# A change to a kernel

A Trainium2 kernel in Tile. Each change is traced through the code before it is run; then its result is given, and at the end why.

## The inputs

From the reference program:

~~~python
kernel_name = 'mk_conv_attn_hybrid_d2_conv_nchw256_2a61af'
~~~

The reference program's inputs, by name, type and shape:

~~~text
x: float32 [8, 256, 32, 32]
L0_conv_norm1_w: float32 [256]
L0_conv_norm1_b: float32 [256]
L0_conv_norm2_w: float32 [256]
L0_conv_norm2_b: float32 [256]
L0_conv_gamma1: float32 [256, 1, 1]
L0_conv_gamma2: float32 [256, 1, 1]
L0_conv_qkv_w: float32 [512, 256]
L0_conv_qkv_g: float32 [512]
L0_conv_qkv_b: float32 [512]
L0_conv_qkv_m: float32 [512]
L0_conv_qkv_v: float32 [512]
L0_conv_pe_w: float32 [256, 1, 3, 3]
L0_conv_pe_g: float32 [256]
L0_conv_pe_b: float32 [256]
L0_conv_pe_m: float32 [256]
L0_conv_pe_v: float32 [256]
L0_conv_proj_w: float32 [256, 256]
L0_conv_proj_g: float32 [256]
L0_conv_proj_b: float32 [256]
L0_conv_proj_m: float32 [256]
L0_conv_proj_v: float32 [256]
L0_conv_pi_w: float32 [1024, 256]
L0_conv_dw_w: float32 [1024, 1, 3, 3]
L0_conv_fft_p: float32 [256, 1, 1, 8, 5]
L0_conv_po_w: float32 [256, 512]
L1_attn_WQ: float32 [256, 256]
L1_attn_WK: float32 [256, 256]
L1_attn_WV: float32 [256, 256]
L1_ffn_Wr: float32 [256, 8]
L1_ffn_br: float32 [8]
L1_ffn_W1: float32 [8, 256, 256]
L1_ffn_b1: float32 [8, 256]
L1_ffn_g1: float32 [8, 256]
L1_ffn_be1: float32 [8, 256]
L1_ffn_m1: float32 [8, 256]
L1_ffn_v1: float32 [8, 256]
L1_ffn_W2: float32 [8, 256, 256]
L1_ffn_b2: float32 [8, 256]
L1_ffn_g2: float32 [8, 256]
L1_ffn_be2: float32 [8, 256]
L1_ffn_m2: float32 [8, 256]
L1_ffn_v2: float32 [8, 256]
L1_ffn_Wo: float32 [8, 256, 256]
L1_ffn_bo: float32 [8, 256]
~~~

## The kernel

This version passes the check below. Parts that the changes do not touch are left out, as marked.

~~~python
# ... lines 1 to 5 stand in the diff
from concourse.masks import make_identity
from concourse._compat import with_exitstack
F32 = mybir.dt.float32
F32R = mybir.dt.float32r
BF16 = mybir.dt.bfloat16
AF = mybir.ActivationFunctionType
ALU = mybir.AluOpType
AX = mybir.AxisListType
PSUM = bass.MemoryType.PSUM
DRAM = bass.MemoryType.DRAM
P = 128
B, C, H, W = 8, 256, 32, 32
N = H * W
HALF = 512
KC = C // P
NH, KD, HD = 4, 32, 64
HID = 2 * C
NE = 8
PS = 8
NT = N // P
QC = 256
# ... lines 27 to 97 left out
):
# ... lines 99 to 101 left out
    const = ctx.enter_context(tc.tile_pool(name="const", bufs=1))
    dram = ctx.enter_context(tc.tile_pool(name="dram", bufs=1, space=DRAM))
    small = ctx.enter_context(tc.tile_pool(name="small", bufs=4))
# ... lines 105 to 121 left out
    def bn_fold(g, b, m, v, eps, name, extra=None):
# ... lines 123 to 125 left out
        nc.scalar.activation(s, cols(v), AF.Sqrt, bias=eps)
# ... lines 127 to 136 left out
    def transpose_rows(p, width, pT, q0, ps_t):
        nj = width // P
        for j0 in range(0, nj, 4):
            jn = min(4, nj - j0)
            tp = ps_t.tile([P, 4, P], F32, tag="tp", name="tp")
            for j in range(jn):
                nc.tensor.transpose(tp[:, j, :], p[:, (j0 + j) * P : (j0 + j + 1) * P], ident)
            nc.scalar.copy(pT[:, j0 : j0 + jn, q0 : q0 + P], tp[:, :jn, :])
    at_d = dram.tile([P, KC, C], F32, name="at_d")
    t_d = [dram.tile([P, KC, N], F32, tag=f"td{b}", name=f"td{b}") for b in range(B)]
    def layer0_shifted():
        with ExitStack() as l0:
            wpool = l0.enter_context(tc.tile_pool(name="w0g", bufs=1))
            one = l0.enter_context(tc.tile_pool(name="one0g", bufs=1))
            two = l0.enter_context(tc.tile_pool(name="two0g", bufs=2))
            ps_s = l0.enter_context(tc.tile_pool(name="ps_s0g", bufs=2, space=PSUM))
            ps_t = l0.enter_context(tc.tile_pool(name="ps_t0g", bufs=2, space=PSUM))
            ps_m = l0.enter_context(tc.tile_pool(name="ps_m0g", bufs=2, space=PSUM))
# ... lines 155 to 176 left out
            with tc.tile_pool(name="fsetg", bufs=1) as fset:
# ... lines 178 to 201 left out
            def dwconv(dst, p, wname, g):
                d3 = dst.rearrange("p (h w) -> p h w", w=W)
                for k in range(9):
                    src = p[:, k // 3 : k // 3 + H, k % 3 : k % 3 + W]
                    wk = col(wname, 9 * g + k)
                    if k == 0:
                        nc.vector.tensor_scalar_mul(d3, src, wk)
                    else:
                        nc.vector.scalar_tensor_tensor(d3, src, wk, d3, ALU.mult, ALU.add)
            def rms_norm(b, wname, bname):
                xn = one.tile([P, KC, N], F32, tag="xn", name="xn")
                for h in range(2):
                    hs = slice(h * HALF, (h + 1) * HALF)
# ... lines 215 to 221 left out
                    nc.scalar.activation(r, ms, AF.Sqrt, bias=eps_rms)
                    nc.vector.reciprocal(r, r)
                    for k in range(KC):
                        nc.vector.tensor_mul(xn[:, k, hs], t[b][:, k, hs], r)
                        nc.scalar.activation(
                            xn[:, k, hs], xn[:, k, hs], AF.Identity, bias=col(bname, k), scale=col(wname, k)
                        )
                return xn
            def conv1x1(ps, w, o0, src, hs):
                for k in range(KC):
                    nc.tensor.matmul(
                        ps, w[:, k, o0 : o0 + P], src[:, k, hs], start=(k == 0), stop=(k == KC - 1)
                    )
            def attention(b):
# ... lines 236 to 238 left out
                for g in range(4):
                    for h in range(2):
                        hs = slice(h * HALF, (h + 1) * HALF)
                        pq = ps_m.tile([P, HALF], F32, tag="mm", name="pq")
                        conv1x1(pq, qkvw, g * P, xn, hs)
                        dst = qk[:, g, hs] if g < 2 else o[:, g - 2, hs]
                        nc.scalar.activation(
                            dst, pq, AF.Identity, bias=qkv_o[:, g : g + 1], scale=qkv_s[:, g : g + 1]
                        )
                        if g >= 2:
                            nc.gpsimd.tensor_copy(interior(vpad[g - 2], h), dst.rearrange("p (h w) -> p h w", w=W))
                vT = one.tile([P, NT, C], F32, tag="vT", name="vT")
                for g in range(KC):
                    for j0 in range(0, NT, 4):
                        tp = ps_t.tile([P, 4, P], F32, tag="tp", name="tpv")
                        for j in range(4):
                            nc.tensor.transpose(tp[:, j, :], o[:, g, (j0 + j) * P : (j0 + j + 1) * P], ident)
                        nc.vector.tensor_copy(vT[:, j0 : j0 + 4, g * P : (g + 1) * P], tp)
                for g in range(KC):
                    dwconv(o[:, g, :], vpad[g], "pe_w", g)
                    nc.scalar.activation(
                        o[:, g, :], o[:, g, :], AF.Identity, bias=pe_o[:, g : g + 1], scale=pe_s[:, g : g + 1]
                    )
                yield
                for hd in range(NH):
                    kp = slice(hd * KD, (hd + 1) * KD)
                    vp = slice((hd % 2) * HD, (hd % 2 + 1) * HD)
                    for qc in range(N // QC):
                        pT = two.tile([P, NT, QC], F32, tag="pT", name="pT")
                        for qt in range(QC // P):
                            q0 = qc * QC + qt * P
                            s = ps_s.tile([P, N], F32, tag="s", name="s")
                            for h in range(2):
                                hs = slice(h * HALF, (h + 1) * HALF)
# ... lines 273 to 279 left out
                            nc.scalar.activation(pr, s, AF.Exp, bias=nm, accum_out=sm)
# ... lines 281 to 296 left out
                for g in range(KC):
                    for h in range(2):
                        hs = slice(h * HALF, (h + 1) * HALF)
# ... lines 300 to 302 left out
                        nc.scalar.activation(
                            a, pp, AF.Identity, bias=proj_o[:, g : g + 1], scale=proj_s[:, g : g + 1]
                        )
                        nc.gpsimd.tensor_add(t[b][:, g, hs], t[b][:, g, hs], a)
            def ffn(b):
# ... lines 308 to 311 left out
                for g in range(ng):
                    halves = []
                    for side in range(2):
                        og = side * ng + g
                        pad = hpad[side]
                        for h in range(2):
                            hs = slice(h * HALF, (h + 1) * HALF)
                            ph = ps_m.tile([P, HALF], F32, tag="mm", name="ph")
                            conv1x1(ph, piw, og * P, xn, hs)
                            nc.scalar.copy(interior(pad, h), ph.rearrange("p (h w) -> p h w", w=W))
                        dst = two.tile([P, N], F32, tag="conv", name="conv", bufs=3)
                        dwconv(dst, pad, "dw_w", og)
                        halves.append(dst.rearrange("p (n r k c) -> p k n r c", r=PS, k=2, c=W // 2))
# ... lines 325 to 330 left out
                    hid.append(act)
                for n in range(H // PS):
# ... lines 333 to 339 left out
                    nc.scalar.copy(z, pz)
# ... lines 341 to 380 left out
    keep = ctx.enter_context(tc.tile_pool(name="keep", bufs=1))
    pe, act, dve, pool = (InOrder(tc, e) for e in (nc.tensor, nc.scalar, nc.vector, nc.gpsimd))
    t = [None] * B
    with ExitStack() as l0:
        wpool = l0.enter_context(tc.tile_pool(name="w0", bufs=1))
        one = l0.enter_context(tc.tile_pool(name="one0", bufs=1))
        two = l0.enter_context(tc.tile_pool(name="two0", bufs=2))
        ps_s = l0.enter_context(tc.tile_pool(name="ps_s0", bufs=2, space=PSUM))
        ps_o = l0.enter_context(tc.tile_pool(name="ps_o0", bufs=1, space=PSUM))
        ps_m = l0.enter_context(tc.tile_pool(name="ps_m0", bufs=2, space=PSUM))
# ... lines 391 to 468 left out
        def rows(ap):
            return ap.rearrange("p (h w) -> p h w", w=W)
        def tap(dst, p, w, k):
            src = p[:, k // 3 : k // 3 + H, k % 3 : k % 3 + W]
            dve.scalar_tensor_tensor(rows(dst), src, w[:, k : k + 1], rows(dst), ALU.mult, ALU.add)
        OTHERS = (0, 1, 2, 3, 5, 6, 7, 8)
        def rms_norm(b, wname, xn, first=False):
# ... lines 476 to 485 left out
            def sums(h):
# ... lines 487 to 551 left out
        def queries_keys(b):
            att[b] = {"xn": one.tile([P, KC, N], F32, tag="xn", name="xn")}
            yield from rms_norm(b, "n1w", att[b]["xn"], b == 0)
            for g, h in ((0, 0), (1, 0), (1, 1), (0, 1)) if b == 0 else ((0, 0), (0, 1), (1, 0), (1, 1)):
# ... lines 556 to 563 left out
                bias = qkv_o[:, g : g + 1]
                act.activation(hi[:, hs], pq, AF.Identity, bias=bias)
                dve.scalar_tensor_tensor(lo[:, hs], pq, bias, hi[:, hs].bitcast(F32), ALU.add, ALU.subtract)
                if b == 0 and (g, h) == (1, 0):
                    st = att[b]["kst"] = one.tile([P, NH, N], F32R, tag="kst", name="kst")
                    for r in range(4):
                        eng, src = ((dve, hi.bitcast(F32)), (pool, lo))[r // 2]
# ... lines 571 to 577 left out
        def stack(b, parts=((0, slice(0, N)), (1, slice(0, N)))):
            for g, part in parts:
# ... lines 580 to 584 left out
                for r in range(4):
                    src = (hi, lo, hi, lo)[r] if g == 0 else (hi, hi, lo, lo)[r]
# ... lines 587 to 591 left out
        def values(b):
# ... lines 593 to 598 left out
            def take(g):
                assert b == 0 or b - 1 in conved
                bias = qkv_o[:, 2 + g : 3 + g]
# ... lines 602 to 605 left out
            def turn(g, h):
                tp = ps_m.tile([P, 4, P], F32, tag="mm", name="tpv")
# ... lines 608 to 637 left out
        def attend(b, at_once):
            qst, kst, vT = (att[b][n] for n in ("qst", "kst", "vT"))
            nj = NT
            todo, late, sums_of = [], [], {}
# ... lines 642 to 680 left out
            def products():
                c, j, pT = late.pop(0)
                if c not in sums_of:
                    sums_of[c] = (
                        ps_o.tile([P, NH // 2, QC], F32, tag="po", name="po"),
                        ps_o.tile([P, QC], F32, tag="sm", name="sums"),
                    )
                product(*sums_of[c], j, pT)
                return c if j == nj - 1 else None
            def closed(c):
                todo.extend(close(c, *sums_of.pop(c)))
            units = [(c, j) for c in range(N // QC) for j in range(nj)]
            since = 0
            while units:
# ... lines 695 to 697 left out
                for c, j in now:
# ... lines 699 to 703 left out
                    ss.append(s)
                for (c, j), s in zip(now, ss):
# ... lines 706 to 710 left out
                    late.append((c, j, pT))
# ... lines 712 to 725 left out
            att[b]["rest"] = close(done, *sums_of.pop(done))
# ... lines 727 to 731 left out
        def project(b, halves):
            for h in halves:
                hs = slice(h * HALF, (h + 1) * HALF)
                assert b in conved and spreads[b] * QC >= (h + 1) * HALF
                if h == 0:
                    both = ps_s.tile([P, KC, HALF], F32, tag="s", name="pp")
                    pps = [both[:, g, :] for g in range(KC)]
# ... lines 739 to 747 left out
        def norm2(b):
            xn2[b] = one.tile([P, KC, N], F32, tag="xn2", name="xn2")
            for n, us in enumerate(rms_norm(b, "n2w", xn2[b])):
                ready2[b] = n == 6
                yield us
        def group_tile(n):
            if n < ng:
                return two.tile([P, N], F32, tag="hid", name="x1", bufs=ng + 1)
            return two.tile([P, N], F32, tag="conv", name="conv", bufs=3)
        def open_group(b, n, pad):
            assert ready2[b]
            dst = group_tile(n)
            yield pad, dst
            for h in range(2):
                hs = slice(h * HALF, (h + 1) * HALF)
                ph = ps_m.tile([P, HALF], F32, tag="mm", name="ph")
                conv1x1(ph, piw, n * P, xn2[b], hs)
                act.activation(interior(pad, h), rows(ph), AF.Identity, bias=pi_o[:, n : n + 1])
                act.activation(dst[:, hs], ph, AF.Identity, bias=dw_o[:, n : n + 1], scale=dw_w[:, n, 4:5])
                yield
        def group_on_pe(b, n):
# ... lines 769 to 771 left out
            for h in range(2):
                hs = slice(h * HALF, (h + 1) * HALF)
                ph = ps_m.tile([P, HALF], F32, tag="mm", name="ph")
                conv1x1(ph, piw, n * P, xn2[b], hs)
                act.activation(interior(pad, h), rows(ph), AF.Identity, bias=pi_o[:, n : n + 1])
            for k in range(9):
                act.activation(diag[:, k, :], ident, AF.Copy, scale=dw_w[:, n, k : k + 1])
            yield
            dst = group_tile(n)
            r = H // 2
            for h in range(2):
# ... lines 783 to 788 left out
                act.copy(dst[:, h * HALF : (h + 1) * HALF], pc)
                if h == 1:
                    hid_of[b]["h"][n] = dst
                    complete(b)
                yield
        def hidden(b, lead, on_pe=(), alone=False):
            opening = cur = None
            on_dve = [n for n in range(2 * ng) if n not in on_pe]
            for i, us in enumerate(lead):
# ... lines 798 to 809 left out
            for m, n in enumerate(on_dve):
                pad, dst = cur
                for i, k in enumerate(OTHERS):
# ... lines 813 to 821 left out
                    tap(dst, pad, dw_w[:, n, :], k)
                    yield 1.3
                hid["h"][n] = dst
                complete(b)
        def groups_on_pe(b, groups):
            for n in groups:
                yield from group_on_pe(b, n)
        def complete(b):
# ... lines 830 to 833 left out
            gate(b)
        def gate(b):
            hid = hid_of[b]
            while len(hid["out"]) < hid["gelu"] and ng + len(hid["out"]) in hid["h"]:
                g = len(hid["out"])
                prod = two.tile([P, N], F32, tag="hid", name="hid", bufs=ng + 1)
                blocks = prod.rearrange("p (n k r c) -> p k n r c", r=PS, k=2, c=W // 2)
                a, b2 = (hid["h"][j].rearrange("p (n r k c) -> p k n r c", r=PS, k=2, c=W // 2) for j in (g, ng + g))
                for k in range(2):
                    dve.tensor_mul(blocks[:, k], a[:, k], b2[:, k])
                hid["out"].append(prod)
                if hid["alone"]:
                    mix(b, g)
        def gelu_steps(b):
            hid = hid_of[b]
            while hid["gelu"] < ng:
                h1 = hid["h"][hid["gelu"]]
                act.activation(h1, h1, AF.Gelu)
                hid["gelu"] += 1
                gate(b)
# ... lines 854 to 865 left out
        def spectrum(b):
            hid = hid_of[b]["out"]
            nb = H // PS
            def first(n):
                assert len(hid) == ng
                if b in mixed:
                    pz = mixed[b][n // 2][:, n % 2]
                    z = two.tile([P, 2, C], F32, tag="ev", name="zf", bufs=3)
                    act.copy(z, pz)
# ... lines 875 to 881 left out
                act.copy(z, pz)
                return z
            def second(z):
# ... lines 885 to 887 left out
                dve.tensor_mul(gf, pf, filt.unsqueeze(1).to_broadcast([P, 2, C]))
# ... lines 889 to 900 left out
            for n in range(nb + 2):
                if n < nb:
                    z[n] = first(n)
# ... lines 904 to 913 left out
        def weave(main, side, every, rest=True):
            for n, us in enumerate(main):
# ... lines 916 to 920 left out
            if rest:
                yield from side
        def none():
            yield from ()
        def later_on(n, steps):
            for _ in range(n):
                yield 0.0
            yield from steps
# ... lines 929 to 1001 left out
        for i, src in enumerate((wqT, wkT)):
            nc.sync.dma_start(lin[:, i], src.rearrange("(k p) o -> p k o", p=P))
        def scores_matrix():
            for i in range(2):
                tp = ps_m.tile([P, KC, KC, P], F32, tag="mm", name="tpw")
                for g in range(KC):
                    for k in range(KC):
                        pe.transpose(tp[:, g, k, :], lin[:, i, k, g * P : (g + 1) * P], ident)
                act.copy(lin[:, 2 + i], tp.rearrange("p g k d -> p g (k d)"))
                yield 0.5
            pa = ps_m.tile([P, KC, C], F32, tag="mm", name="pa")
            for g in range(KC):
                for k in range(KC):
                    pe.matmul(
                        pa[:, g, :], lin[:, 3, k, g * P : (g + 1) * P], lin[:, 2, k, :], start=(k == 0), stop=(k == KC - 1)
                    )
            act.activation(lin[:, 0], pa, AF.Copy, scale=1.0 / math.sqrt(C))
# ... lines 1019 to 1037 left out
        bad = keep.tile([1, 1], mybir.dt.int32, name="bad")
# ... lines 1039 to 1043 left out
    wm = ctx.enter_context(tc.tile_pool(name="wm", bufs=1))
    wrs = wm.tile([P, KC, NE], F32, name="wrs")
    nc.sync.dma_start(wrs, wr.rearrange("(k p) e -> p k e", p=P))
    brs = wm.tile([1, NE], F32, name="brs")
    nc.sync.dma_start(brs, br)
    wT = wm.tile([4 * NE, N], F32R, name="wT")
    w_of = []
    for e in range(NE):
        w_of.append([])
        for name in ("w1", "w2", "wo"):
            w_ = wm.tile([P, KC, C], F32, tag=f"{name}_{e}", name=f"{name}_{e}")
            w_of[e].append(w_)
    nc.vector.tensor_scalar_mul(wrs, wrs, 1.0 / B)
    sel_ = wm.tile([4 * NE, NE, P], F32, tag="tz0", name="sel_")
    nc.gpsimd.memset(sel_, 0.0)
    for half in range(2):
        nc.gpsimd.affine_select(
            out=sel_, in_=sel_, compare_op=ALU.not_equal, fill=1.0, base=-NE * half,
            pattern=[[-1, NE], [0, P]], channel_multiplier=1,
        )
# ... lines 1064 to 1077 stand in the diff
                a11, a21, a12, a22 = (w_[:, k, g * P : (g + 1) * P] for k in range(KC) for g in range(KC))
                dve.tensor_add(s_[:, 0, :], a21, a22)
                yield
                dve.tensor_sub(s_[:, 1, :], s_[:, 0, :], a11)
                yield
# ... lines 1083 to 1089 stand in the diff
        B4 = src.rearrange("p k (c n) -> p (k c) n", n=QC)
        dve.tensor_sub(T[:, 0:2, :], B4[:, 1::2, :], B4[:, 0:2, :])
        dve.tensor_add(T[:, 2, :], T[:, 1, :], B4[:, 0, :])
# ... lines 1093 to 1104 stand in the diff
        dve.tensor_reduce(gs, lg, AX.X, ALU.max)
        dve.tensor_sub(ge, lg, gs.unsqueeze(2).to_broadcast([P, nt, NE]))
        act.activation(ge, ge, AF.Exp)
        yield 1.0
        dve.tensor_reduce(gs, ge, AX.X, ALU.add)
        dve.reciprocal(gs, gs)
        dve.tensor_mul(ge, ge, gs.unsqueeze(2).to_broadcast([P, nt, NE]))
        g4 = wm.tile([P, nt, 4, NE], F32R, tag="g4", name="g4", bufs=1)
        ge = ge.unsqueeze(2).to_broadcast([P, nt, 2, NE])
        dve.tensor_copy(g4[:, :, 0::2, :], ge)
        dve.tensor_sub(g4[:, :, 1::2, :], ge, g4[:, :, 0::2, :].bitcast(F32))
        yield 1.0
        pwT = rows_of()
        for i in range(nt):
            pe.transpose(pwT[:, i * P : (i + 1) * P], g4[:, i].bitcast(F32).rearrange("p a e -> p (a e)"), ident)
        dve.tensor_copy(wT[:, h * HALF : (h + 1) * HALF], pwT)
        yield 0.5
    def load_experts():
        for e in range(NE):
            for w_, src in zip(w_of[e], (w1, w2, wo)):
                nc.sync.dma_start(w_, src[e].rearrange("(k p) o -> p k o", p=P))
    z = {}
    with ExitStack() as l1:
        wpool = l1.enter_context(tc.tile_pool(name="w1", bufs=1))
        one = l1.enter_context(tc.tile_pool(name="one1", bufs=1))
        two = l1.enter_context(tc.tile_pool(name="two1", bufs=2))
        tiny = l1.enter_context(tc.tile_pool(name="tiny1", bufs=4))
        ps_s = l1.enter_context(tc.tile_pool(name="ps_s1", bufs=2, space=PSUM))
        ps_t = l1.enter_context(tc.tile_pool(name="ps_t1", bufs=2, space=PSUM))
        ps_m = l1.enter_context(tc.tile_pool(name="ps_m1", bufs=2, space=PSUM))
# ... lines 1135 to 1138 left out
        at = wpool.tile([P, KC, C], F32, name="at")
        nc.sync.dma_start(at, at_d)
        def load_w(name, src):
            w_ = two.tile([P, KC, C], F32, tag=name, name=name, bufs=1)
            nc.sync.dma_start(w_, src.rearrange("(k p) o -> p k o", p=P))
            return w_
# ... lines 1145 to 1156 left out
        def layer_norm(b, dst, tiles=range(NT)):
# ... lines 1158 to 1160 left out
            for i0 in range(0, n, 2):
                tp = ps_t.tile([P, 2, C], F32, tag="tp", name="tpt")
                for i in range(2):
                    for k in range(KC):
                        c0 = (t0 + i0 + i) * P
                        pe.transpose(tp[:, i, k * P : (k + 1) * P], t[b][:, k, c0 : c0 + P], ident)
                act.copy(zt[:, i0 : i0 + 2, :], tp)
# ... lines 1168 to 1190 left out
            for i0 in range(0, n, 2):
                if i0 + 4 < n:
                    scaled(i0 + 4)
                tp = ps_t.tile([P, KC, 2, P], F32, tag="tp", name="tpz")
                for i in range(2):
                    for k in range(KC):
                        pe.transpose(tp[:, k, i, :], zt[:, i0 + i, k * P : (k + 1) * P], ident)
                act.copy(dst[:, :, i0 * P : (i0 + 2) * P], tp.rearrange("p k i c -> p k (i c)"))
                yield 0.9
        rm_of, rm_d, rb_of = {}, {}, {}
        def statistics(b, dst):
            zt = dst.rearrange("p k n -> p (k n)").rearrange("p (i c) -> p i c", c=C)
            mv = tiny.tile([P, NT, 2], F32, tag="mv", name="mv", bufs=2)
            for i0 in range(0, NT, 2):
                tp = ps_t.tile([P, 2, C], F32, tag="tp", name="tpt")
                for i in range(2):
                    for k in range(KC):
                        c0 = (i0 + i) * P
                        pe.transpose(tp[:, i, k * P : (k + 1) * P], t[b][:, k, c0 : c0 + P], ident)
                act.copy(zt[:, i0 : i0 + 2, :], tp)
# ... lines 1211 to 1227 left out
        def turned(b):
            tp = ps_t.tile([2 * NT, P], F32, tag="tp", name="tpr")
            pe.transpose(tp, rm_of.pop(b).rearrange("p a i -> p (a i)"), ident)
            rmT = tiny.tile([2 * NT, P], F32, tag="rmT", name="rmT", bufs=1)
            act.copy(rmT, tp)
# ... lines 1233 to 1237 left out
        def apply(b, dst):
            rb = rb_of.pop(b)
            for h in range(2):
                hs = slice(h * HALF, (h + 1) * HALF)
                for k in range(KC):
                    dve.tensor_sub(dst[:, k, hs], t[b][:, k, hs], rb[:, 1, hs])
                    yield 0.4
                    dve.tensor_mul(dst[:, k, hs], dst[:, k, hs], rb[:, 0, hs])
# ... lines 1246 to 1249 left out
        def first_norm(b):
            z[b] = two.tile([P, KC, N], F32, tag="z", name="z1")
            yield from layer_norm(b, z[b])
        def keys(b):
            kk = kk_of[b] = two.tile([P, KC, N], F32, tag="kk", name="kk")
            for h in range(2):
                hs = slice(h * HALF, (h + 1) * HALF)
                for g in range(KC):
# ... lines 1258 to 1260 left out
                    act.copy(kk[:, g, hs], pk)
                    yield 1.7
        def values(b):
            v = v_of[b] = two.tile([P, NT, C], F32, tag="v", name="v")
            for j in range(0, NT, 2):
                pv = ps_m.tile([P, 2, C], F32, tag="mm", name="pv")
                for i in range(2):
                    js = slice((j + i) * P, (j + i + 1) * P)
                    for k in range(KC):
                        pe.matmul(pv[:, i, :], z[b][:, k, js], wv_s[:, k, :], start=(k == 0), stop=(k == KC - 1))
                act.copy(v[:, j : j + 2, :], pv)
# ... lines 1272 to 1284 left out
        def second_norm_half(b):
            yield from until((b, HALF // QC - 1))
            nc.sync.dma_start(feat_d, feat[:, :, HALF:])
            hs = slice(0, HALF)
            z2 = two.tile([P, KC, N], F32, tag="z2", name="z2", bufs=1)[:, :, :HALF]
            yield from layer_norm(b, z2, range(NT // 2))
# ... lines 1291 to 1296 left out
        def causal(b):
            for i in range(NT):
                yield from scores(b, i)
                yield from follow()
                if b >= 1:
                    next(sums, None)
        def follow():
            if ready:
                yield from product(*ready.pop(0))
            if late:
                norm(*late.pop(0))
            if len(turns) > 2 or (turns and not late and turns[0][0] == B - 1 and ended):
                b, i = turns.pop(0)
                yield from turn(b, i)
                if i % nq == nq - 1:
                    ready.append((b, i // nq))
        def scores(b, i):
            q0, width = i * P, (i + 1) * P
            s = ps_s.tile([P, N], F32, tag="s", name="s1")
            for h in range(2):
                hs = slice(h * HALF, (h + 1) * HALF)
                for k in range(KC):
                    pe.matmul(s[:, hs], z[b][:, k, q0:width], kk_of[b][:, k, hs], start=(k == 0), stop=(k == KC - 1))
                if h == 0 and b >= 1:
                    next(sums, None)
# ... lines 1322 to 1325 left out
            act.activation(pr[:, :width], s[:, :width], AF.Exp, bias=nm)
            late.append((i, s, pr, width))
            turns.append((b, i))
# ... lines 1329 to 1338 left out
        def turn(b, i):
# ... lines 1340 to 1343 left out
            for j0 in range(0, i + 1, 4):
                jn = min(4, i + 1 - j0)
                tp = ps_t.tile([P, 4, P], F32, tag="tp", name="tp")
                for j in range(jn):
                    pe.transpose(tp[:, j, :], pr[:, (j0 + j) * P : (j0 + j + 1) * P], ident)
                act.copy(pT[b, qc][:, j0 : j0 + jn, qt * P : (qt + 1) * P], tp[:, :jn, :])
# ... lines 1350 to 1364 left out
        def beside(b):
            more = b + 1 < B
            if more:
                z[b + 1] = two.tile([P, KC, N], F32, tag="z", name="z1")
                yield from statistics(b + 1, z[b + 1])
                yield from pause(6)
                turned(b + 1)
                to_all_rows(b + 1)
            if b >= 1:
                yield from until((b - 1, N // QC - 1))
                z2 = two.tile([P, KC, N], F32, tag="z2", name="z2", bufs=1)
                yield from statistics(b - 1, z2)
            else:
                yield from pause(6)
            if more:
                yield from apply(b + 1, z[b + 1])
            else:
                yield from pause(6)
            yield from pause(5)
# ... lines 1384 to 1386 left out
            if more:
                yield from keys(b + 1)
            else:
                yield from pause(6)
            if b >= 1:
                yield from apply(b - 1, z2)
                normed(b - 1, z2)
            if more:
                yield from values(b + 1)
            else:
                yield from second_norm_half(b)
                yield from gate(
                    0, feat, ps_m.tile([P, NT // 2, NE], F32, tag="mm", name="lg"), lambda: ps_t.tile([4 * NE, HALF], F32, tag="tp", name="pwT")
                )
        def last():
            yield from causal(B - 1)
            ended.append(True)
            while turns or ready:
                yield from follow()
        ended = []
        sums = weight_sums(two)
# ... lines 1408 to 1411 left out
                pass
        load_t(2)
        for b in range(B):
            if b == 2:
                z0 = wm.tile([P, KC, HALF], F32, name="z0")
                nc.sync.dma_start(z0, z_d[0][:, :, :HALF])
            if b == 4:
                boT = wm.tile([4 * NE, KC, P], F32R, name="boT")
                bo_g = cols("bo").rearrange("p (e g) -> p g e", g=KC).unsqueeze(2).to_broadcast([P, KC, 2, NE])
                bo4 = wm.tile([P, KC, 4, NE], F32R, name="bo4")
                dve.tensor_copy(bo4[:, :, 0:2, :], bo_g)
                dve.tensor_sub(bo4[:, :, 2:4, :], bo_g, bo4[:, :, 0:2, :].bitcast(F32))
                pb = ps_m.tile([4 * NE, KC, P], F32, tag="mm", name="pbo")
                for g in range(KC):
                    pe.transpose(pb[:, g, :], bo4[:, g].bitcast(F32).rearrange("p a e -> p (a e)"), ident)
                dve.tensor_copy(boT, pb)
                tz0 = column_sums(z0, wm.tile([P, 4, QC], F32, tag="tz0", name="tz0"))
            together(last() if b == B - 1 else causal(b), beside(b), 1.1)
# ... lines 1430 to 1442 stand in the diff
            b11, b21, b22 = src[:, 0, :QC], src[:, 1, :QC], src[:, 1, QC:]
            return [
                [(s_[:, 0, :], T[:, 0, :]), (a11, b11)],
                [(a12, b21), (s_[:, 1, :], T[:, 2, :])],
                [(s_[:, 2, :], b22), (s3, T[:, 1, :])],
                [(a22, T[:, 3, :])],
            ]
        halves = [(h, b) for h in range(2) for b in range(B)]
        pieces = [(h, b, e) for h, b in halves for e in range(NE)]
        zs, ts, tz, gate_of, bias_of, h1_of, h2_of, acc_of = {}, {}, {}, {}, {}, {}, {}, {}
        def cut(h):
            return slice(h * HALF, (h + 1) * HALF)
# ... lines 1455 to 1528 stand in the diff
            def sums():
                h2_of[h, b, e] = h2, column_sums(h2, sums_tile("t2"))
            soon[0].append(gated)
            soon[1].append(sums)
            yield
        def layer3(h, b, e):
            plan = pairs(e, 2, *h2_of.pop((h, b, e)))
            if e == 0:
                acc_of[h, b] = [ps_q.tile([P, 2, QC], F32, tag=f"q{i}", name=f"q{i}") for i in range(4)]
            q = acc_of[h, b]
            if e == NE - 1:
                c = hp.tile([P, 8, QC], F32, tag="qs", name="qs", bufs=1)
            for i, two_ in enumerate(plan):
                for j, (lhs, rhs) in enumerate(two_):
                    pe.matmul(
                        q[i][:, j, :], lhs, rhs, start=(e == 0 and j == 0), stop=(e == NE - 1 and j == len(two_) - 1)
                    )
                if e == NE - 1:
                    to = (2 * i - 2) % 8
                    act.copy(c[:, to : to + len(two_), :], q[i][:, : len(two_), :])
                    if i == 3:
                        close(h, b, c)
                yield
        def close(h, b, c):
            t = ts.pop((h, b))
            dve.tensor_add(c[:, 0:2, :], c[:, 0:2, :], c[:, 7:8, :].to_broadcast([P, 2, QC]))
            dve.tensor_add(c[:, 2:4, :], c[:, 2:4, :], c[:, 1:2, :].to_broadcast([P, 2, QC]))
            dve.tensor_add(c[:, 2, :], c[:, 2, :], c[:, 6, :])
            dve.tensor_add(c[:, 4, :], c[:, 4, :], c[:, 3, :])
            dve.tensor_add(c[:, 6, :], c[:, 6, :], c[:, 3, :])
            t4 = t.rearrange("p k (c n) -> p (k c) n", n=QC)
            dve.tensor_add(t4, t4, c[:, 0::2, :])
            nc.sync.dma_start(ov[b][:, :, cut(h)], t)
        def last_norm():
# ... lines 1563 to 1569 stand in the diff
            mv = hp.tile([P, nt, 2], F32, tag="lmv", name="mv", bufs=1)
# ... lines 1571 to 1577 stand in the diff
                act.copy(zt[:, i0 : i0 + 2, :], tp)
                yield
                for i in range(i0, i0 + 2):
                    st = hp.tile([P, 6], F32, tag="lst", name="st")
                    dve.bn_stats(st, zt[:, i, :])
                    dve.bn_aggr(mv[:, i, :], st)
            y = hp.tile([P, nt], F32, tag="ly", name="y1", bufs=1)
            r = hp.tile([P, nt], F32, tag="lr", name="r1", bufs=1)
            pool.tensor_scalar(y, mv[:, :, 1], LN_EPS, None, ALU.add)
            pool.tensor_tensor(r, y, mhalf, ALU.pow)
            pool.tensor_mul(y, y, r)
            pool.tensor_mul(y, y, r)
            pool.tensor_scalar(y, y, -0.5, 1.5, ALU.mult, ALU.add)
            pool.tensor_mul(r, r, y)
            for _ in range(2):
                yield
            for i0 in range(0, nt, 2):
# ... lines 1595 to 1601 stand in the diff
                act.copy(z2[:, :, i0 * P : (i0 + 2) * P], tp.rearrange("p k i c -> p k (i c)"))
                yield
            nc.sync.dma_start(z_d[B - 1][:, :, HALF:], z2)
# ... lines 1605 to 1647 stand in the diff
            if n >= LAG3:
                three = layer3(*pieces[n - LAG3])
            now, soon[:] = list(soon), [[], [], []]
# ... lines 1651 to 1658 stand in the diff
    "x", "vecs", "qkv_wT", "proj_wT", "pi_wT", "po_wT", "fft_pT", "wqT", "wkT", "wvT",
    "wr", "br", "w1", "w2", "wo", "c_dft", "c_idft", "c_sel",
]
def _dft_constants(np):
    ps, nv = PS, PS // 2 + 1
    yy, xx = np.meshgrid(np.arange(ps), np.arange(ps), indexing="ij")
    basis, sel = [], []
    for v in range(nv):
        for u in range(ps):
            edge = v in (0, ps // 2)
            if edge and u > ps // 2:
                continue
            alone = edge and u in (0, ps // 2)
            row = np.zeros((ps, nv))
            row[u, v] += 0.5 if edge else 1.0
            if edge:
                row[(-u) % ps, v] += 0.5
            phase = 2.0 * np.pi * (u * yy + v * xx) / ps
            norm = np.sqrt((1.0 if alone else 2.0) / (ps * ps))
            basis.append(norm * np.cos(phase))
            sel.append(row)
            if not alone:
                basis.append(norm * np.sin(phase))
                sel.append(row)
# ... lines 1683 to 1688 left out
    sel = np.concatenate([sel, sel]).T
    return [np.ascontiguousarray(a, dtype=np.float32) for a in (dft, dft.T, sel)]
def kernel(**inputs):
    import numpy as _np
    import concourse.bacc as _bacc
    import concourse.tile as _tile
    from concourse import mybir as _mybir
    from concourse.bass_utils import run_bass_kernel_spmd as _run
# ... lines 1697 to 1702 left out
    def groups(a):
        return a.reshape(-1, P).T
# ... lines 1705 to 1720 left out
    given = {
        "x": i["x"],
        "vecs": _np.concatenate([v[name] for name, _ in _VEC], axis=1),
        "qkv_wT": i[l0 + "qkv_w"][perm].T,
        "proj_wT": i[l0 + "proj_w"].T,
        "pi_wT": i[l0 + "pi_w"].T,
        "po_wT": i[l0 + "po_w"].T,
        "fft_pT": i[l0 + "fft_p"].reshape(C, -1).T,
        "wqT": i["L1_attn_WQ"].T,
        "wkT": i["L1_attn_WK"].T,
        "wvT": i["L1_attn_WV"].T,
        "wr": i[l1 + "Wr"],
        "br": i[l1 + "br"].reshape(1, NE),
# ... lines 1734 to 1742 left out
    for name in _ARRAYS:
        a = _np.ascontiguousarray(given[name])
        arrays[f"in_{name}_dram"] = a
        args.append(nc.dram_tensor(f"in_{name}_dram", a.shape, _mybir.dt.from_np(a.dtype), kind="ExternalInput").ap())
    args.append(nc.dram_tensor("out_0_dram", (B, C, H, W), F32, kind="ExternalOutput").ap())
# ... lines 1748 to 1751 left out
~~~

## The check

Each version is built for the chip and then run in the instruction-level simulator with its race detector on. The run must end, and the outputs must be finite and agree with the reference within bounds. A version can fail by a data race, a semaphore race, a deadlock, NaN or inf, wrong values, a read of memory that it has not written, or a refusal by the build. The simulator fills memory that was never written with NaN and refuses most reads of bytes that still belong to an earlier tile. Tile gives a tile its slot at its first write; tiles of one tag take their slots in the order in which the code first writes them, while other ready work may be reordered; a deadlock over slots is found when the kernel is built. The race detector takes semaphore waits and drains, with what follows from them, as order. Queue order serves between TensorE's matmuls and transposes, except in the row-tile case below; on another engine it does not order a compute instruction's write after an earlier compute instruction's read, whatever the distance. It also counts as data races, when nothing orders them, two engines on one PSUM bank and 32-partition quadrant, reads included; two matmuls from different row tiles of one tiling mode into one bank and quadrant; and two Pool instructions in which different Q7 cores both read or both write the same 16 partitions, the cores being counted from each operand's start partition. A wait on an engine's compute instruction covers its earlier compute instructions. Most reads of SBUF or PSUM bytes last written under another tensor's name are refused, padding included.

## Change 1, to the kernel above

~~~diff
--- before.py
+++ after.py
@@ -1,5 +1,6 @@
 import math
 from contextlib import ExitStack, suppress
+from functools import partial
 import concourse.bass as bass
 import concourse.tile as tile
 from concourse import mybir
@@ -1064,14 +1065,12 @@
     sel8 = wm.tile([4 * NE, NE, P], F32R, name="sel8")
     nc.gpsimd.tensor_copy(sel8, sel_)
     sums_of = [[None] * 3 for _ in range(NE)]
-    def seven(e):
-        return e % 2 == 1
     sums_d = dram.tile([NE, 3, P, 3, P], F32, name="sums_d")
     def weight_sums(space):
         for e in range(NE):
-            for l in (0, 1, 2) if seven(e) else (0, 2):
+            for l in range(3):
                 w_ = w_of[e][l]
-                if e == 0:
+                if e == 0 and l != 1:
                     s_ = sums_of[e][l] = wm.tile([P, 3, P], F32, tag=f"ws{e}_{l}", name=f"ws{e}_{l}")
                 else:
                     s_ = space.tile([P, 3, P], F32, tag="ws", name="ws", bufs=2)
@@ -1083,7 +1082,7 @@
                 dve.tensor_sub(a21, a11, a21)
                 yield
                 dve.tensor_sub(s_[:, 2, :], a12, s_[:, 1, :])
-                if e:
+                if e or l == 1:
                     nc.sync.dma_start(sums_d[e, l], s_)
                 yield
     def column_sums(src, T):
@@ -1093,12 +1092,16 @@
         dve.tensor_sub(T[:, 3, :], B4[:, 2, :], T[:, 2, :])
         return T
     feat_d = dram.tile([P, KC, HALF], F32, name="feat_d")
-    def gate(h, sums, lg, rows_of):
+    def gate(h, sums, lg, rows_of, keep=False):
         nt = NT // 2
         for i in range(nt):
             for k in range(KC):
                 pe.matmul(lg[:, i, :], sums[:, k, i * P : (i + 1) * P], wrs[:, k, :], start=(k == 0), stop=False)
             pe.matmul(lg[:, i, :], ones[0:1, :], brs, start=False, stop=True)
+        if keep:
+            lgs = wm.tile([P, nt, NE], F32, tag="lgs", name="lgs", bufs=1)
+            act.copy(lgs, lg)
+            lg = lgs
         yield 2.0
         ge = wm.tile([P, nt, NE], F32, tag="ge", name="ge", bufs=1)
         gs = wm.tile([P, nt], F32, tag="gs", name="gs", bufs=1)
@@ -1430,13 +1433,13 @@
         nc.sync.dma_start(u_d[B - 1][:, :, HALF:], t[B - 1][:, :, HALF:])
     with ExitStack() as l2:
         hp = l2.enter_context(tc.tile_pool(name="hp", bufs=2))
-        ps_a = l2.enter_context(tc.tile_pool(name="ps_a2", bufs=2, space=PSUM))
-        ps_b = l2.enter_context(tc.tile_pool(name="ps_b2", bufs=2, space=PSUM))
+        ps_a = l2.enter_context(tc.tile_pool(name="ps_a2", bufs=1, space=PSUM))
+        ps_b = l2.enter_context(tc.tile_pool(name="ps_b2", bufs=1, space=PSUM))
         ps_q = l2.enter_context(tc.tile_pool(name="ps_q2", bufs=1, space=PSUM))
         s1, o1 = bn_fold("g1", "be1", "m1", "v1", eps_moe, "bn1", extra="b1")
         s2, o2 = bn_fold("g2", "be2", "m2", "v2", eps_moe, "bn2", extra="b2")
         def sums_tile(name):
-            return hp.tile([P, 4, QC], F32, tag=name, name=name, bufs=3 if name == "t2" else 2)
+            return hp.tile([P, 4, QC], F32, tag=name, name=name, bufs=2)
         def pairs(e, l, src, T):
             w_, s_ = w_of[e][l], sums_of[e][l]
             a11, s3, a12, a22 = (w_[:, k, g * P : (g + 1) * P] for k in range(KC) for g in range(KC))
@@ -1455,74 +1458,70 @@
         def fetch(i):
             if i < len(halves):
                 h, b = halves[i]
-                ts[h, b] = hp.tile([P, KC, HALF], F32, tag="t", name="te", bufs=3)
+                ts[h, b] = hp.tile([P, KC, HALF], F32, tag="t", name="te", bufs=2)
                 nc.sync.dma_start(ts[h, b], u_d[b][:, :, cut(h)])
         def fetch_z(i):
             if i < len(halves):
                 h, b = halves[i]
                 zs[h, b] = hp.tile([P, KC, HALF], F32, tag="z", name="ze", bufs=2)
                 nc.sync.dma_start(zs[h, b], z_d[b][:, :, cut(h)])
+        spare = [0]
+        def bank(shape, name):
+            return ps_b.tile(shape, F32, tag=f"pm{spare[0]}", name=name)
         def gate_rows(h, e):
             wb = gate_of[h, e] = hp.tile([P, HALF], F32, tag=f"wb{e}", name=f"wb{e}", bufs=1)
-            pw = ps_b.tile([P, HALF], F32, tag="pm", name="pw")
+            pw = bank([P, HALF], "pw")
             pe.matmul(pw, sel8[:, e, :], wT[:, cut(h)], start=True, stop=True)
             act.copy(wb, pw)
-        def gated_bias(h):
-            gb = bias_of[h] = hp.tile([P, KC, HALF], F32, tag="gb", name="gb", bufs=1)
-            for g in range(KC):
-                pw = ps_b.tile([P, HALF], F32, tag="pm", name="pg")
-                pe.matmul(pw, boT[:, g, :], wT[:, cut(h)], start=True, stop=True)
-                act.copy(gb[:, g, :], pw)
+        def gated_bias(h, g):
+            if g == 0:
+                bias_of[h] = hp.tile([P, KC, HALF], F32, tag="gb", name="gb", bufs=1)
+            pw = bank([P, HALF], "pg")
+            pe.matmul(pw, boT[:, g, :], wT[:, cut(h)], start=True, stop=True)
+            act.copy(bias_of[h][:, g, :], pw)
         soon = [[], [], []]
-        def by_seven(plan, dst, scale, bias, space, tag):
-            first = hp.tile([P, 2, QC], F32, tag="first", name="first", bufs=3)
-            def of(i):
-                pm = space.tile([P, 2, QC], F32, tag=tag, name=f"{tag}{i}")
-                for j, (lhs, rhs) in enumerate(plan[i]):
-                    pe.matmul(pm[:, j, :], lhs, rhs, start=True, stop=True)
-                return pm
-            def both(x):
-                return x.unsqueeze(1).to_broadcast([P, 2, QC])
-            act.copy(first, of(0))
+        def by_seven(e, l, src, T, dst, scale, bias, space, tag, n):
+            w_, s_ = w_of[e][l], sums_of[e][l]
+            a11, s3, a12, a22 = (w_[:, k, g * P : (g + 1) * P] for k in range(KC) for g in range(KC))
+            b11, b21, b22 = src[:, 0, :QC], src[:, 1, :QC], src[:, 1, QC:]
+            first = hp.tile([P, 2, QC], F32, tag="first", name="first", bufs=2)
+            u = hp.tile([P, QC], F32, tag="u", name="u", bufs=2)
+            q = space.tile([P, 2, QC], F32, tag=f"{tag}{n % 2}", name=f"{tag}q")
+            pe.matmul(q[:, 0, :], a11, b11, start=True, stop=False, skip_group_check=True)
+            pe.matmul(q[:, 1, :], s3, T[:, 1, :], start=False, stop=False, skip_group_check=True)
+            act.copy(first, q)
             yield
-            dve.tensor_add(dst[:, 0:2, :], of(1), both(first[:, 1, :]))
+            pe.matmul(q[:, 0, :], s_[:, 1, :], T[:, 2, :], start=False, stop=False, skip_group_check=True)
+            act.copy(u, q[:, 0, :])
+            p2 = space.tile([P, QC], F32, tag=f"{tag}{(n + 1) % 2}", name=f"{tag}2")
+            pe.matmul(p2, a12, b21, start=True, stop=True)
+            dve.tensor_add(dst[:, 0, :], p2, first[:, 0, :])
+            act.activation(dst[:, 0, :], dst[:, 0, :], AF.Relu, bias=bias[:, 0:1], scale=scale[:, 0:1])
             yield
-            dve.tensor_add(dst[:, 2:4, :], of(2), both(dst[:, 1, :]))
-            dve.tensor_add(dst[:, 1, :], dst[:, 2, :], first[:, 0, :])
-            act.activation(dst[:, 0:2, :], dst[:, 0:2, :], AF.Relu, bias=bias[:, 0:1], scale=scale[:, 0:1])
+            pe.matmul(q[:, 1, :], a22, T[:, 3, :], start=False, stop=False, skip_group_check=True)
+            pe.matmul(q[:, 0, :], s_[:, 0, :], T[:, 0, :], start=False, stop=False, skip_group_check=True)
+            dve.tensor_add(dst[:, 2, :], q[:, 1, :], u)
+            dve.tensor_add(dst[:, 3, :], q[:, 0, :], first[:, 1, :])
+            act.activation(dst[:, 2:4, :], dst[:, 2:4, :], AF.Relu, bias=bias[:, 1:2], scale=scale[:, 1:2])
             yield
-            dve.tensor_add(dst[:, 2, :], dst[:, 3, :], of(3)[:, 0, :])
-            dve.tensor_add(dst[:, 3, :], dst[:, 3, :], first[:, 0, :])
-            act.activation(dst[:, 2:4, :], dst[:, 2:4, :], AF.Relu, bias=bias[:, 1:2], scale=scale[:, 1:2])
+            pe.matmul(q[:, 0, :], s_[:, 2, :], b22, start=False, stop=False, skip_group_check=True)
+            act.activation(dst[:, 1, :], q[:, 0, :], AF.Relu, bias=bias[:, 0:1], scale=scale[:, 0:1])
         def layer1(h, b, e):
             h1 = hp.tile([P, 4, QC], F32, tag="h1", name="h1", bufs=3)
             c = slice(KC * e, KC * e + 2)
-            yield from by_seven(pairs(e, 0, zs[h, b], tz[h, b]), h1, s1[:, c], o1[:, c], ps_a, "pa")
+            yield from by_seven(e, 0, zs[h, b], tz[h, b], h1, s1[:, c], o1[:, c], ps_a, "pa", e)
             h1 = h1.rearrange("p (k c) n -> p k (c n)", k=KC)
             h1_of[h, b, e] = h1, None
             def sums():
                 h1_of[h, b, e] = h1, column_sums(h1, sums_tile("t1"))
-            if seven(e):
-                soon[2].append(sums)
+            soon[2].append(sums)
             yield
         def layer2(h, b, e):
             h1, T = h1_of.pop((h, b, e))
             h2 = hp.tile([P, KC, HALF], F32, tag="h2", name="h2", bufs=3)
-            if seven(e):
-                c = slice(KC * e, KC * e + 2)
-                h2_4 = h2.rearrange("p k (c n) -> p (k c) n", n=QC)
-                yield from by_seven(pairs(e, 1, h1, T), h2_4, s2[:, c], o2[:, c], ps_b, "pm")
-            else:
-                w_ = w_of[e][1]
-                for g in range(KC):
-                    pm = ps_b.tile([P, HALF], F32, tag="pm", name="pm")
-                    for k in range(KC):
-                        pe.matmul(pm, w_[:, k, g * P : (g + 1) * P], h1[:, k, :], start=(k == 0), stop=(k == KC - 1))
-                    c = KC * e + g
-                    act.activation(h2[:, g, :], pm, AF.Relu, bias=o2[:, c : c + 1], scale=s2[:, c : c + 1])
-                    if g == 0:
-                        yield
-                        yield
+            c = slice(KC * e, KC * e + 2)
+            h2_4 = h2.rearrange("p k (c n) -> p (k c) n", n=QC)
+            yield from by_seven(e, 1, h1, T, h2_4, s2[:, c], o2[:, c], ps_b, "pm", e)
             gate = gate_of[h, e].unsqueeze(1).to_broadcast([P, KC, HALF])
             def gated():
                 dve.tensor_mul(h2, h2, gate)
@@ -1563,7 +1562,7 @@
             nt = NT // 2
             both = hp.tile([P, 2, nt, C], F32, tag="qs", name="lastz", bufs=1)
             zt, z2 = both[:, 0], both[:, 1].rearrange("p i c -> p (i c)").rearrange("p (k n) -> p k n", k=KC)
-            x1 = hp.tile([P, KC, HALF], F32, tag="t", name="lastt", bufs=3)
+            x1 = hp.tile([P, KC, HALF], F32, tag="t", name="lastt", bufs=2)
             nc.sync.dma_start(x1, u_d[B - 1][:, :, HALF:])
             sums = hp.tile([P, KC, HALF], F32, tag="z", name="lastf", bufs=2)
             nc.sync.dma_start(sums, feat_d)
@@ -1571,7 +1570,7 @@
             for _ in range(4):
                 yield
             for i0 in range(0, nt, 2):
-                tp = ps_b.tile([P, 2, C], F32, tag="pm", name="tpt")
+                tp = bank([P, 2, C], "tpt")
                 for i in range(2):
                     for k in range(KC):
                         pe.transpose(tp[:, i, k * P : (k + 1) * P], x1[:, k, (i0 + i) * P : (i0 + i + 1) * P], ident)
@@ -1595,7 +1594,7 @@
                 for i in range(i0, i0 + 2):
                     dve.tensor_scalar(zt[:, i, :], zt[:, i, :], mv[:, i, 0:1], r[:, i : i + 1], ALU.subtract, ALU.mult)
                 yield
-                tp = ps_b.tile([P, KC, 2, P], F32, tag="pm", name="tpz")
+                tp = bank([P, KC, 2, P], "tpz")
                 for i in range(2):
                     for k in range(KC):
                         pe.transpose(tp[:, k, i, :], zt[:, i0 + i, k * P : (k + 1) * P], ident)
@@ -1605,43 +1604,42 @@
             dve.tensor_add(sums, sums, z2)
             yield
             yield from gate(
-                1, sums, ps_b.tile([P, nt, NE], F32, tag="pm", name="lg"), lambda: ps_b.tile([4 * NE, HALF], F32, tag="pm", name="pwT")
+                1, sums, bank([P, nt, NE], "lg"), lambda: bank([4 * NE, HALF], "pwT"), True
             )
         def fetch_sums(e):
-            for l in (0, 1, 2) if seven(e) else (0, 2):
+            for l in range(3) if e else (1,):
                 sums_of[e][l] = hp.tile([P, 3, P], F32, tag=f"ws{e}_{l}", name=f"ws{e}_{l}", bufs=1)
                 nc.sync.dma_start(sums_of[e][l], sums_d[e, l])
         zs[halves[0]] = z0
         fetch_sums(1)
+        fetch_sums(0)
         between = last_norm()
         next(between)
         fetch_sums(2)
         fetch(0)
         for e in range(3, NE):
             fetch_sums(e)
-        fetch(1)
         tz[halves[0]] = tz0
         LAG2, LAG3 = 2, 4
         for n in range(len(pieces) + LAG3):
             one_ = two_ = three = iter(())
+            spare[0] = (n + 1) % 2
+            rows = []
             if n < len(pieces):
                 h, b, e = pieces[n]
                 i = n // NE
-                if b == 0:
-                    if e == 2:
-                        gated_bias(h)
-                if n >= 1 and pieces[n - 1][1] == 0:
-                    gate_rows(pieces[n - 1][0], pieces[n - 1][2])
                 if e == 1:
                     fetch_z(i + 1)
-                if (i > 1 and e == 1) or (i == 1 and e == 5):
-                    fetch(i + 2)
-                if i == 1 and e == 2:
-                    fetch(2)
+                if e == 6:
+                    fetch(i + 1)
                 if e == 3:
                     dve.tensor_add(ts[h, b], ts[h, b], bias_of[h])
                 if e == 5 and i + 1 < len(halves):
                     tz[halves[i + 1]] = column_sums(zs[halves[i + 1]], sums_tile("tz"))
+                if b == 0:
+                    rows.append(partial(gate_rows, h, e))
+                    if e in (1, 2):
+                        rows.append(partial(gated_bias, h, e - 1))
                 one_ = layer1(h, b, e)
             if 0 <= n - LAG2 < len(pieces):
                 two_ = layer2(*pieces[n - LAG2])
@@ -1651,8 +1649,11 @@
             for i in range(4):
                 for stage in (one_, two_, three):
                     next(stage, None)
-                if i % 2:
+                if i % 2 == 0:
                     next(between, None)
+                if i == 2:
+                    for row in rows:
+                        row()
                 for step in now[i] if i < 3 else ():
                     step()
 _ARRAYS = [
~~~

### Trace

1. Hunks in order.
- Import: `partial`.
- `weight_sums`: all three `l` for every expert; (0,1) goes through tag `ws` to `sums_d`.
- `gate`: `keep` copies PSUM `lg` into new `wm` tile `lgs`, [P,4,8] F32.
- Pools: `ps_a`, `ps_b` go to bufs=1; `t2` drops from 3 to 2.
- Tag `t` drops from 3 to 2; `bank` picks `pm0`/`pm1` by `spare[0]`; `gated_bias` takes one `g`.
- `by_seven` is rewritten: tiles `first`, `u`, `q`, `p2`, accumulation inside `q`. `layer2` always uses it.
- `last_norm`: `t` bufs, `bank` tiles, `keep=True`.
- Driver: `fetch_sums(0)`, no `fetch(1)`, new fetch times, `rows` at i=2, `between` at i=0 and 2.

2. Does `weight_sums` finish? Each (e,l) has four yields, so 24 pairs need 96 calls; before it was 20 pairs, 80 calls. No drain follows the `for b` loop before the `u_d` store. The printed calls are one in `causal` and one in `scores` at h==0, for b from 1 to 7: 2*8*7 = 112. The 96th executes the last subtraction and DMA. 96 is below 112, so it closes.

3. Is every sum tile available? (0,0) and (0,2) stay in `wm`. (0,1) now meets `if e or l == 1`, is stored, and `fetch_sums(0)` reads `l in (1,)`. Experts 1 to 7 store and fetch three each. `a21` is overwritten in `w_` for even experts at l=1 too; the old direct matmul that needed the original is removed, and the new code reads that block as `s3`.

4. Algebra. Let A=s0·T0, B=a11·b11, C=a12·b21, D=s1·T2, E=s2·b22, F=s3·T1, G=a22·T3. Old results: dst0=B+C, dst1=A+B+D+E, dst2=B+D+F+G, dst3=A+B+D+F. New: `first`=[B,F]; q0 becomes B+D, copied to `u`; dst0=C+B. Then q1=F+G and q0=B+D+A; dst2=q1+u=F+G+B+D; dst3=q0+F. Finally q0 adds E and dst1=A+B+D+E. All four agree. Relu uses channel column 0 for dst 0,1 and column 1 for 2,3, matching `(k c)`.

5. Does q1 start correctly with `start=False`? The first matmul into q0 has `start=True` over 128 output partitions. The Trainium skill's PSUM page says this clears the written bits of the whole 2 KiB bank in the written quadrants. `q` is 2*256*4 = 2048 B, one bank, so q1 finds clear bits and overwrites. No later `start=True` enters this bank while `q` lives. q0's bits are set, so D, A and E add. The groups use disjoint columns. A synchronised read in mid-group is allowed by that page. `skip_group_check=True` is passed through `pe`; the wrapper's body is left out, so its acceptance is not shown.

6. Bank races inside `q`. PE writes B,F; ACT reads; PE adds D; ACT reads q0 into `u`; PE adds G and A; DVE reads q1 then q0; PE adds E; ACT reads q0. Could PE add G during the ACT read of q0? They are disjoint columns of one bank, but Tile serialises two engines on one bank within a tensor, so that is ordered. PE-to-PE is queue order with full-array operands. ACT and DVE reads of `q` always have a PE write between them. DVE adds have one PSUM input each, the other being `first` or `u` in SBUF.

7. PSUM count: `pa0,pa1` + `pm0,pm1` + q0..q3 = 8 banks, as before.

8. Slots of `ps_a`. Expert 0: q in pa0, p2 in pa1, released at i=1. Expert 1: q in pa1 at i=0, free; p2 in pa0 at i=1, after expert 0's last ACT read at its i=3. Expert 7 uses pa1 for q and the next expert 0 uses pa0, so the alternation persists.

9. Slots of `ps_b` against `bank`. At n=10, layer2 handles e=0: q in pm0, p2 in pm1, and `spare[0]` = 11%2 = 1. At i=0 `between` may use pm1: its previous user was q of e=7 at n=9, finished at i=3. p2 wants pm1 at i=1. Every `bank` user must be evacuated within its step: `tpt` and `tpz` are followed by `act.copy` before a yield, `pwT` by `dve.tensor_copy`. Would `lg` be held across yields? `act.copy(lgs, lg)` precedes `yield 2.0`, so it is released. `rows` at i=2 come after p2's DVE read at i=1, and each copies out at once. At n=11, q of e=1 takes pm1, free. Closed.

10. SBUF rings. `first` and `u`: bufs 2, one each for layer1 and layer2 per n, last read at i=2. `h1` lives n..n+2, three slots. T `t1` is made at n+1 i=2 and read through n+2 i=2; the next uses the other slot. `t2` is written at n+3 i=1 and last read in layer3 at n+4; the third is written at n+5, so two slots suffice. `h2` lives n+2..n+4, three slots.

11. Ring `t` with two slots. Writes: x1, ts[0], ts[1] at n=6, ts[2] at n=14. x1's printed transposes come early: `between` resumes twice per n after the initial call, and the fourth wait plus two tiles are past by n=2. In general `fetch(i+1)` at n=8i+6 reuses ts[i-1], stored by `close` at n=8i+3. The last, i=14: fetch at 118, close at 115. The bias add at n=8i+3 has its tile fetched at 8i-2.

12. Tags `qs` and `z`. `lastz` is last read by `dve.tensor_add(sums, sums, z2)`, resume 13, counting 4+2+2+4 yields: n=5, i=2. Layer3's first `c` is at n=11. `lastf` is last read by the gate matmuls at n=6; its slot is next wanted at n=9. No slot cycle.

13. Bias and gates. `gated_bias(0,0)` is at n=1 and `(0,1)` at n=2, before the add at n=3. For h=1 they come at 65 and 66; the old `gb` was last read at 59. `gate_rows(h,e)` is at i=2 of its own n, and layer2 looks it up at n+2, i=3. Rewriting `wb{e}` at 64+e follows the last old read at 59+e. The second-half `wT`, needed from n=64, comes from `between`, finished soon after n=6.

14. Space in `hp`: -4096 (`t2`), -4096 (`t`), -2048 (`first`), +2048 (`u`), +4*1536 = +6144 (`ws0_1,ws2_1,ws4_1,ws6_1`): net -2048 B. `wm` gains 128 B, also during layer 1; the full total cannot be formed, but the growth is small. The new DVE, ACT and PE operands are F32 in legal memories.

15. Weighing. No fault was met. The riskiest access is the ungrouped `start=False` matmul into q1 and the mid-group reads of `q`; the whole-bank clear by the q0 `start=True`, with Tile's bank ordering, closes it as to values and order. Residual doubts are the unseen wrapper keyword and 128 B of `wm`. The forecast is a pass.

Verdict before the run: it passes the check (chance of passing: 86 in 100).

### Result

The version passed the check.

## Why change 1 passed

A near version deadlocked:

~~~text
DeadlockException: Deadlock detected!
Tile tpt_24851 (needed by I-24852, InstMatmult from kernel.py::73) is waiting for a slot of tag 'pm0' of pool 'ps_b2' (bufs=1); all of that tag's slots are held by pmq_24829.
Tile te_25093 (needed by I-25094, InstDMACopy from kernel.py::1457) is waiting for a slot of tag 't' of pool 'hp' (bufs=2); all of that tag's slots are held by lastt_24709, te_24720.
Tile ze_25301 (needed by I-25302, InstDMACopy from kernel.py::1462) is waiting for a slot of tag 'z' of pool 'hp' (bufs=2); all of that tag's slots are held by lastf_24711, ze_24776.
If the tiles on a line above must be live at the same time, raise bufs= for their tag or give some of them another tag.
[cut]
~~~

From that version to this one (the hunks that bear on the fault; 3 others are left out):

~~~diff
--- before.py
+++ after.py
@@ -1092,5 +1093,5 @@
         return T
     feat_d = dram.tile([P, KC, HALF], F32, name="feat_d")
-    def gate(h, sums, lg, rows_of):
+    def gate(h, sums, lg, rows_of, keep=False):
         nt = NT // 2
         for i in range(nt):
@@ -1098,4 +1099,8 @@
                 pe.matmul(lg[:, i, :], sums[:, k, i * P : (i + 1) * P], wrs[:, k, :], start=(k == 0), stop=False)
             pe.matmul(lg[:, i, :], ones[0:1, :], brs, start=False, stop=True)
+        if keep:
+            lgs = wm.tile([P, nt, NE], F32, tag="lgs", name="lgs", bufs=1)
+            act.copy(lgs, lg)
+            lg = lgs
         yield 2.0
         ge = wm.tile([P, nt, NE], F32, tag="ge", name="ge", bufs=1)
@@ -1461,8 +1466,7 @@
                 zs[h, b] = hp.tile([P, KC, HALF], F32, tag="z", name="ze", bufs=2)
                 nc.sync.dma_start(zs[h, b], z_d[b][:, :, cut(h)])
-        flips = [0]
+        spare = [0]
         def bank(shape, name):
-            flips[0] += 1
-            return ps_b.tile(shape, F32, tag=f"pm{flips[0] % 2}", name=name)
+            return ps_b.tile(shape, F32, tag=f"pm{spare[0]}", name=name)
         def gate_rows(h, e):
             wb = gate_of[h, e] = hp.tile([P, HALF], F32, tag=f"wb{e}", name=f"wb{e}", bufs=1)
@@ -1470,10 +1474,10 @@
             pe.matmul(pw, sel8[:, e, :], wT[:, cut(h)], start=True, stop=True)
             act.copy(wb, pw)
-        def gated_bias(h):
-            gb = bias_of[h] = hp.tile([P, KC, HALF], F32, tag="gb", name="gb", bufs=1)
-            for g in range(KC):
-                pw = bank([P, HALF], "pg")
-                pe.matmul(pw, boT[:, g, :], wT[:, cut(h)], start=True, stop=True)
-                act.copy(gb[:, g, :], pw)
+        def gated_bias(h, g):
+            if g == 0:
+                bias_of[h] = hp.tile([P, KC, HALF], F32, tag="gb", name="gb", bufs=1)
+            pw = bank([P, HALF], "pg")
+            pe.matmul(pw, boT[:, g, :], wT[:, cut(h)], start=True, stop=True)
+            act.copy(bias_of[h][:, g, :], pw)
         soon = [[], [], []]
         def by_seven(e, l, src, T, dst, scale, bias, space, tag, n):
@@ -1601,5 +1605,5 @@
             yield
             yield from gate(
-                1, sums, bank([P, nt, NE], "lg"), lambda: bank([4 * NE, HALF], "pwT")
+                1, sums, bank([P, nt, NE], "lg"), lambda: bank([4 * NE, HALF], "pwT"), True
             )
         def fetch_sums(e):
@@ -1620,12 +1624,9 @@
         for n in range(len(pieces) + LAG3):
             one_ = two_ = three = iter(())
+            spare[0] = (n + 1) % 2
+            rows = []
             if n < len(pieces):
                 h, b, e = pieces[n]
                 i = n // NE
-                if b == 0:
-                    if e == 2:
-                        gated_bias(h)
-                if n >= 1 and pieces[n - 1][1] == 0:
-                    gate_rows(pieces[n - 1][0], pieces[n - 1][2])
                 if e == 1:
                     fetch_z(i + 1)
@@ -1636,4 +1637,8 @@
                 if e == 5 and i + 1 < len(halves):
                     tz[halves[i + 1]] = column_sums(zs[halves[i + 1]], sums_tile("tz"))
+                if b == 0:
+                    rows.append(partial(gate_rows, h, e))
+                    if e in (1, 2):
+                        rows.append(partial(gated_bias, h, e - 1))
                 one_ = layer1(h, b, e)
             if 0 <= n - LAG2 < len(pieces):
@@ -1645,6 +1650,9 @@
                 for stage in (one_, two_, three):
                     next(stage, None)
-                if i % 2:
+                if i % 2 == 0:
                     next(between, None)
+                if i == 2:
+                    for row in rows:
+                        row()
                 for step in now[i] if i < 3 else ():
                     step()
~~~

The easiest break is the two one-slot PSUM tags `pm0` and `pm1`. In `by_seven`, `q` keeps its tag from trip i=0 until the activation at i=3, so a `bank` tile written between those trips must use the other tag. `spare[0] = (n + 1) % 2` ensures this. At n=2, layer 2 handles e=0 with `q` in `pm0` and `tpt` gets `pm1`. At i=0 it is copied out before `p2` needs `pm1` at i=1. The row tiles run at i=2, after `p2` has been read.

The near version used `flips[0] % 2`. At n=1, `gate_rows` makes flip 1 and the first `tpt` flip 2. At n=2, `gated_bias` makes 3 and 4, `gate_rows` 5, and the second `tpt`, at i=1, flip 6: `pm0`. The message says exactly this: `tpt_24851` waits for `pm0`, held by `pmq_24829`. The matmuls that finish `q` are written after that transpose on TensorE, which likely closes the cycle; the body of `InOrder` is not printed. The `te` and `ze` lines are likely consequences.

The deciding rule, from the message and the code: a one-slot tag cannot serve a tile needed before its holder's last use can issue. `act.copy(lgs, lg)` likewise stops `lg` holding a bank over yields; its removal alone is not run.

On a chip. No chip run of this version is shown, and a pass in the simulator leaves that open.

The trace in hindsight. The forecast was right. Step 9 decided it, from the parity of `spare[0]` and evacuation before each yield; it sampled n=10, while the near version failed at n=2, where the same parity holds. Recounted: 96 of 112 calls; 8 banks; net -2048 B in `hp`; closes at 8i+3; `gb` last read at 59 and written from 65. Step 5 left the wrapper's acceptance of `skip_group_check=True` open, and step 14 left the `wm` total open; the pass settles both for the build.

To carry over. When a rotating PSUM pool is replaced by one-slot parity tags, tie each side tile's tag to the bank left free in that trip, and check that it is copied out before the next claimant. A free-running counter shared by several callers drifts out of step with the main tiles.
